# Start-up weight loading: more staging buffers, new stage assignment and earlier load slots

A Trainium2 kernel in raw Bass, reviewed for correctness before it was run.

## The reference

~~~python
import numpy as np
import jax
import jax.numpy as jnp
def _softmax(x, axis=-1):
    return jax.nn.softmax(x, axis=axis)
def _gelu(x):
    return jax.nn.gelu(x, approximate=True)
def _silu(x):
    return jax.nn.silu(x)
def _sigmoid(x):
    return jax.nn.sigmoid(x)
def _layernorm(x, axis=-1, eps=1e-05):
    m = jnp.mean(x, axis=axis, keepdims=True)
    v = jnp.var(x, axis=axis, keepdims=True)
    return (x - m) / jnp.sqrt(v + eps)
def _scatter_add(tgt, idx, src, axis=0):
    return tgt.at[idx].add(src)
def _segment_sum(src, seg, n):
    return jax.ops.segment_sum(src, seg, n)
kernel_name = 'mk_decoder_postln_d1_seqx_r4_de9041'
def setup_inputs(seed: int=0):
    np.random.seed(seed)
    _w = jnp.asarray
    def _rec_inputs():
        import jax
        import jax.numpy as jnp
        _rk = jax.random.key(seed)
        x = -0.0002928 + 1 * jax.random.normal(jax.random.fold_in(_rk, 1), (64, 128, 256), jnp.float32)
        _lenS = 128 - jax.random.randint(jax.random.fold_in(_rk, 7), (64,), 0, max(1, 128 // 4) + 1, jnp.int32)
        _lenS2 = 128 - jax.random.randint(jax.random.fold_in(_rk, 8), (64,), 0, max(1, 128 // 4) + 1, jnp.int32)
        _ctx_1024P = jax.random.normal(jax.random.fold_in(_rk, 11), (64, 16, 256), jnp.float32)
        _ctx_1024c = jax.random.dirichlet(jax.random.fold_in(_rk, 511), 0.3 * jnp.ones((16,), jnp.float32), (64, 128))
        _ctx_1024t = jnp.einsum('bsk,bkd->bsd', _ctx_1024c, _ctx_1024P)
        _ctx_1024t = _ctx_1024t * jax.lax.rsqrt(jnp.mean(jnp.square(_ctx_1024t)) + 1e-12) * 0.953939
        ctx_1024 = -1.39393e-06 + 0.999914 * (_ctx_1024t + 0.3 * jax.random.normal(jax.random.fold_in(_rk, 611), (64, 128, 256), jnp.float32))
        return (x, ctx_1024)
    x, ctx_1024 = _rec_inputs()
    def _L0_attn_setup():
        import jax, jax.numpy as jnp
        import numpy as np
        import math
        B, T, E, H, DQ, NB, MAXLEN = (4, 256, 256, 16, 64, 10, 256)
        NEG = -1000000000.0
        def _attn_forward(X, Wq, bq, Wk, Wv, Wproj, bproj, Wr, br, b_nd):
            b, t, e = X.shape
            maxlen = b_nd.shape[1]
            nb = b_nd.shape[0]
            h = H
            dq = Wq.shape[1] // h
            Q = (X @ Wq + bq).reshape(b, t, h, dq).transpose(0, 2, 1, 3)
            K = (X @ Wk).reshape(b, t, h, dq).transpose(0, 2, 1, 3)
            V = (X @ Wv).reshape(b, t, h, dq).transpose(0, 2, 1, 3)
            R = (X @ Wr + br).reshape(b, t, h, nb).transpose(0, 2, 1, 3)
            d = jnp.arange(t)[:, None] - jnp.arange(t)[None, :]
            valid = (d >= 0) & (d < maxlen)
            bias = jnp.where(valid, 0.0, NEG).astype(jnp.float32)
            D_ntT = jnp.where(valid[None, :, :], b_nd[:, jnp.clip(d, 0, maxlen - 1)], 0.0)
            extra = jnp.einsum('bhtn,ntp->bhtp', R, D_ntT)
            logits = jnp.einsum('bhtd,bhpd->bhtp', Q, K) / math.sqrt(dq) + bias + extra
            W = jax.nn.softmax(logits, axis=-1)
            A = jnp.einsum('bhtp,bhpd->bhtd', W, V)
            A = A.transpose(0, 2, 1, 3).reshape(b, t, h * dq)
            return A @ Wproj + bproj
        key = jax.random.key(seed)
        k = jax.random.split(key, 10)
        X = jax.random.normal(k[0], (B, T, E), jnp.float32)
        Wq = jax.random.normal(k[1], (E, H * DQ), jnp.float32) * (0.1 / math.sqrt(E))
        bq = jnp.zeros((H * DQ,), jnp.float32)
        Wk = jax.random.normal(k[2], (E, H * DQ), jnp.float32) * (0.2 / math.sqrt(E))
        Wv = jax.random.normal(k[3], (E, H * DQ), jnp.float32) * (1.0 / math.sqrt(E))
        Wproj = jax.random.normal(k[4], (H * DQ, E), jnp.float32) * (1.0 / math.sqrt(H * DQ))
        bproj = jnp.zeros((E,), jnp.float32)
        Wr = jax.random.normal(k[5], (E, H * NB), jnp.float32) * (0.1 / math.sqrt(E))
        br = jnp.zeros((H * NB,), jnp.float32)
        b_nd = jax.random.normal(k[6], (NB, MAXLEN), jnp.float32) * 0.2
        return dict(X=X, Wq=Wq, bq=bq, Wk=Wk, Wv=Wv, Wproj=Wproj, bproj=bproj, Wr=Wr, br=br, b_nd=b_nd)
    _L0_attn_all = _L0_attn_setup()
    _L0_attn_in = {k: v for k, v in _L0_attn_all.items() if k in ('Wq', 'bq', 'Wk', 'Wv', 'Wproj', 'bproj', 'Wr', 'br', 'b_nd')}
    del _L0_attn_all
    def _L0_xattn_setup():
        import jax, jax.numpy as jnp
        import numpy as np
        HEADS = 16
        NEG = -1000000000.0
        key = jax.random.key(seed)
        ks = jax.random.split(key, 7)
        B, T, C = (2, 512, 256)
        s = 1.0 / np.sqrt(C)
        return {'q': jax.random.normal(ks[0], (B, T, C), jnp.float32), 'k': jax.random.normal(ks[1], (B, T, C), jnp.float32), 'v': jax.random.normal(ks[2], (B, T, C), jnp.float32), 'Wq': jax.random.normal(ks[3], (C, C), jnp.float32) * s, 'Wk': jax.random.normal(ks[4], (C, C), jnp.float32) * s, 'Wv': jax.random.normal(ks[5], (C, C), jnp.float32) * s, 'Wo': jax.random.normal(ks[6], (C, C), jnp.float32) * s}
    _L0_xattn_all = _L0_xattn_setup()
    _L0_xattn_in = {k: v for k, v in _L0_xattn_all.items() if k in ('Wq', 'Wk', 'Wv', 'Wo')}
    del _L0_xattn_all
    def _L0_ffn_setup():
        import jax, jax.numpy as jnp
        import numpy as np
        E = 8
        TOP_K = 2
        H = 256
        I = 128
        B, S = (2, 512)
        def _moe_forward(hidden_states, w_gate, w_fc, w_proj):
            b, s, h = hidden_states.shape
            x = hidden_states.reshape(-1, h)
            T = x.shape[0]
            router_logits = x @ w_gate.T
            topk_vals, topk_idx = jax.lax.top_k(router_logits, TOP_K)
            router_weights = jax.nn.softmax(topk_vals.astype(jnp.float32), axis=-1).astype(x.dtype)
            gates = jnp.zeros((T, E), x.dtype).at[jnp.arange(T)[:, None], topk_idx].add(router_weights)
            hmid = jax.nn.gelu(jnp.einsum('th,eih->tei', x, w_fc), approximate=False)
            y = jnp.einsum('tei,ehi->teh', hmid, w_proj)
            out = jnp.einsum('teh,te->th', y, gates)
            return out.reshape(b, s, h)
        key = jax.random.key(seed)
        k0, k1, k2, k3 = jax.random.split(key, 4)
        std = 0.02
        return {'hidden_states': jax.random.normal(k0, (B, S, H), dtype=jnp.float32), 'w_gate': jax.random.normal(k1, (E, H), dtype=jnp.float32) * std, 'w_fc': jax.random.normal(k2, (E, I, H), dtype=jnp.float32) * std, 'w_proj': jax.random.normal(k3, (E, H, I), dtype=jnp.float32) * (std / np.sqrt(48.0))}
    _L0_ffn_all = _L0_ffn_setup()
    _L0_ffn_in = {k: v for k, v in _L0_ffn_all.items() if k in ('w_gate', 'w_fc', 'w_proj')}
    del _L0_ffn_all
    return {'x': x, 'ctx_1024': ctx_1024, 'L0_attn_Wq': _L0_attn_in['Wq'], 'L0_attn_bq': _L0_attn_in['bq'], 'L0_attn_Wk': _L0_attn_in['Wk'], 'L0_attn_Wv': _L0_attn_in['Wv'], 'L0_attn_Wproj': _L0_attn_in['Wproj'], 'L0_attn_bproj': _L0_attn_in['bproj'], 'L0_attn_Wr': _L0_attn_in['Wr'], 'L0_attn_br': _L0_attn_in['br'], 'L0_attn_b_nd': _L0_attn_in['b_nd'], 'L0_xattn_Wq': _L0_xattn_in['Wq'], 'L0_xattn_Wk': _L0_xattn_in['Wk'], 'L0_xattn_Wv': _L0_xattn_in['Wv'], 'L0_xattn_Wo': _L0_xattn_in['Wo'], 'L0_ffn_w_gate': _L0_ffn_in['w_gate'], 'L0_ffn_w_fc': _L0_ffn_in['w_fc'], 'L0_ffn_w_proj': _L0_ffn_in['w_proj']}
def reference(x, ctx_1024, L0_attn_Wq, L0_attn_bq, L0_attn_Wk, L0_attn_Wv, L0_attn_Wproj, L0_attn_bproj, L0_attn_Wr, L0_attn_br, L0_attn_b_nd, L0_xattn_Wq, L0_xattn_Wk, L0_xattn_Wv, L0_xattn_Wo, L0_ffn_w_gate, L0_ffn_w_fc, L0_ffn_w_proj):
    import jax
    import jax.numpy as jnp
    def _L0_attn_ref(X, Wq, bq, Wk, Wv, Wproj, bproj, Wr, br, b_nd):
        import jax, jax.numpy as jnp
        import numpy as np
        import math
        B, T, E, H, DQ, NB, MAXLEN = (4, 256, 256, 16, 64, 10, 256)
        NEG = -1000000000.0
        def _attn_forward(X, Wq, bq, Wk, Wv, Wproj, bproj, Wr, br, b_nd):
            b, t, e = X.shape
            maxlen = b_nd.shape[1]
            nb = b_nd.shape[0]
            h = H
            dq = Wq.shape[1] // h
            Q = (X @ Wq + bq).reshape(b, t, h, dq).transpose(0, 2, 1, 3)
            K = (X @ Wk).reshape(b, t, h, dq).transpose(0, 2, 1, 3)
            V = (X @ Wv).reshape(b, t, h, dq).transpose(0, 2, 1, 3)
            R = (X @ Wr + br).reshape(b, t, h, nb).transpose(0, 2, 1, 3)
            d = jnp.arange(t)[:, None] - jnp.arange(t)[None, :]
            valid = (d >= 0) & (d < maxlen)
            bias = jnp.where(valid, 0.0, NEG).astype(jnp.float32)
            D_ntT = jnp.where(valid[None, :, :], b_nd[:, jnp.clip(d, 0, maxlen - 1)], 0.0)
            extra = jnp.einsum('bhtn,ntp->bhtp', R, D_ntT)
            logits = jnp.einsum('bhtd,bhpd->bhtp', Q, K) / math.sqrt(dq) + bias + extra
            W = jax.nn.softmax(logits, axis=-1)
            A = jnp.einsum('bhtp,bhpd->bhtd', W, V)
            A = A.transpose(0, 2, 1, 3).reshape(b, t, h * dq)
            return A @ Wproj + bproj
        return _attn_forward(X, Wq, bq, Wk, Wv, Wproj, bproj, Wr, br, b_nd)
    def _L0_xattn_ref(q, k, v, Wq, Wk, Wv, Wo):
        import jax, jax.numpy as jnp
        import numpy as np
        HEADS = 16
        NEG = -1000000000.0
        B, T, C = q.shape
        h = HEADS
        dk = C // h
        def proj(x, W):
            return (x @ W.T).reshape(B, T, h, dk).transpose(0, 2, 1, 3)
        qh, kh, vh = (proj(q, Wq), proj(k, Wk), proj(v, Wv))
        scale = jnp.asarray(dk, q.dtype) ** 0.5
        scores = jnp.einsum('bhqd,bhkd->bhqk', qh / scale, kh)
        causal = jnp.tril(jnp.ones((T, T), dtype=bool))
        scores = jnp.where(causal[None, None], scores, jnp.asarray(NEG, scores.dtype))
        attn = jax.nn.softmax(scores, axis=-1)
        out = jnp.einsum('bhqk,bhkd->bhqd', attn, vh)
        concat = out.transpose(0, 2, 1, 3).reshape(B, T, C)
        return concat @ Wo.T
    def _L0_ffn_ref(hidden_states, w_gate, w_fc, w_proj):
        import jax, jax.numpy as jnp
        import numpy as np
        E = 8
        TOP_K = 2
        H = 256
        I = 128
        B, S = (2, 512)
        def _moe_forward(hidden_states, w_gate, w_fc, w_proj):
            b, s, h = hidden_states.shape
            x = hidden_states.reshape(-1, h)
            T = x.shape[0]
            router_logits = x @ w_gate.T
            topk_vals, topk_idx = jax.lax.top_k(router_logits, TOP_K)
            router_weights = jax.nn.softmax(topk_vals.astype(jnp.float32), axis=-1).astype(x.dtype)
            gates = jnp.zeros((T, E), x.dtype).at[jnp.arange(T)[:, None], topk_idx].add(router_weights)
            hmid = jax.nn.gelu(jnp.einsum('th,eih->tei', x, w_fc), approximate=False)
            y = jnp.einsum('tei,ehi->teh', hmid, w_proj)
            out = jnp.einsum('teh,te->th', y, gates)
            return out.reshape(b, s, h)
        return _moe_forward(hidden_states, w_gate, w_proj=w_proj, w_fc=w_fc)
    x = _layernorm(x + _L0_attn_ref(x, L0_attn_Wq, L0_attn_bq, L0_attn_Wk, L0_attn_Wv, L0_attn_Wproj, L0_attn_bproj, L0_attn_Wr, L0_attn_br, L0_attn_b_nd), axis=-1)
    x = _layernorm(x + _L0_xattn_ref(x, ctx_1024, ctx_1024, L0_xattn_Wq, L0_xattn_Wk, L0_xattn_Wv, L0_xattn_Wo), axis=-1)
    x = _layernorm(x + _L0_ffn_ref(x, L0_ffn_w_gate, L0_ffn_w_fc, L0_ffn_w_proj), axis=-1)
    return x
_drawn_inputs = setup_inputs
def setup_inputs(seed=0):
    import zlib
    import numpy as np
    out = dict(_drawn_inputs(seed))
    spreads = {'L0_attn_bq': (0.0, 0.8), 'L0_attn_bproj': (0.0, 0.1), 'L0_attn_br': (0.0, 0.8)}
    factors = {'L0_attn_Wq': 8.0,
     'L0_attn_Wk': 8.0,
     'L0_attn_Wr': 6.348,
     'L0_attn_b_nd': 4.462,
     'L0_ffn_w_gate': 8.0,
     'L0_ffn_w_fc': 8.0,
     'L0_ffn_w_proj': 8.0}
    for name, (base, spread) in spreads.items():
        noise = np.random.default_rng([zlib.crc32(name.encode()), seed]).standard_normal(out[name].shape)
        drawn = base * np.exp(spread * noise) if base else spread * noise
        out[name] = jnp.asarray(drawn.astype(out[name].dtype))
    for name, factor in factors.items():
        out[name] = (out[name] * factor).astype(out[name].dtype)
    return out
~~~

## The kernel before

This version passed the check below.

Parts that the change does not touch are left out, as marked.

~~~python
from contextlib import ExitStack
import concourse.bass as bass
from concourse import mybir
F32 = mybir.dt.float32
F32R = mybir.dt.float32r
U32 = mybir.dt.uint32
ALU = mybir.AluOpType
ACT = mybir.ActivationFunctionType
P = 128
BIG = 1.0e9
EPS = 1e-5
FILL = [
    ([], [("MOT", 0, -3), ("WO", 0, -2)]),
    ([("Q", 2, 0), ("WON", 0, -2)], [("LN3", 0, -3), ("QX", 0, -1), ("WOT", 0, -2)]),
    ([("K", 2, 0), ("LN2", 0, -2)], [("V", 2, 0), ("X2T", 0, -2), ("X2L", 0, -2)]),
    ([("Q", 3, 0)], [("KX", 0, -1), ("RT", 0, -2)]),
    ([("K", 3, 0), ("GX", 0, -2)], [("V", 3, 0), ("XS", 0, 1), ("GA", 0, -2)]),
    ([], [("VX", 0, -1), ("R", 0, 1), ("GATE", 0, -2)]),
    ([("Q", 0, 1), ("RS", 0, 1)], [("K", 0, 1), ("GT", 0, -2)]),
    ([("R", 1, 1), ("X1C", 0, -1)], [("V", 0, 1), ("C", 0, 1), ("RS", 1, 1)]),
    ([("C", 1, 1), ("WP", 0, 0)], [("R", 2, 1), ("C", 2, 1), ("RS", 2, 1)]),
    ([("C", 3, 1)], [("R", 3, 1), ("C", 4, 1), ("RS", 3, 1)]),
    ([("C", 5, 1), ("WP", 1, 0), ("FC", 0, -2)],
     [("FC", 1, -2), ("WPN", 0, 0), ("GB", 0, -2), ("FC", 2, -2), ("HG", 0, -2), ("FC", 3, -2), ("WPT", 0, 0)]),
    ([("GB", 1, -2), ("LN1", 0, 0)], [("HG", 1, -2), ("Q", 1, 1), ("X1T", 0, 0), ("X1L", 0, 0)]),
    ([("GB", 2, -2)], [("MO", 0, -2), ("C", 6, 1), ("HG", 2, -2)]),
    ([("GB", 3, -2), ("K", 1, 1)], [("MO", 1, -2), ("C", 7, 1), ("HG", 3, -2)]),
    ([("V", 1, 1), ("CS", 0, 0)], [("MO", 2, -2)]),
    ([], [("MO", 3, -2), ("MON", 0, -2)]),
]
SLOTS = len(FILL)
BANKED = {"Q": 4, "K": 4, "V": 4, "R": 4, "C": 8, "X1T": 1, "QX": 1, "KX": 1, "VX": 1,
          "WO": 1, "X2T": 1, "RT": 1, "GT": 1, "FC": 4, "GB": 4}
BANK_ORDER = [it for a, b in FILL for it in a + b if it[0] in BANKED]
BANK = {(w, n): j % 2 for j, (w, n, _) in enumerate(BANK_ORDER)}
def decoder_kernel(nc, x, x_t, ctx_t, wq, bq, wk, wv, wproj, bproj, wr, br, b_diag,
                   xwq_t, xwk_t, xwv_t, xwo_t, wg_t, wfc_t, wpj_t, consts, out):
    B, T, E = x.shape
    NG = B // 2
    HD = wq.shape[1]
    H = 16
    DQ = HD // H
    NB = b_diag.shape[0] // 12
    NE, I = wfc_t.shape[1], wfc_t.shape[2]
    XD = E // H
    KC = E // P
    N2 = 2 * T
    LO_ROW = 32
    GR = LO_ROW + NE
    RW = 4 * NB
    R3 = 3 * RW
    ROW = 4 * T + T
    assert T == P and E == 2 * P and DQ == 64 and XD == 16 and I == P and NE == 8 and R3 <= P
    scratch = nc.dram_tensor("bias_scratch", [8, T * ROW], F32, kind="Internal").ap()
    with ExitStack() as es:
        def sb(name, cols, dt=F32, parts=P):
            return es.enter_context(nc.sbuf_tensor(name, [parts, cols], dt))
        def ps(name):
            return es.enter_context(nc.psum_tensor(name, [P, 512], F32))
        def sem(name):
            return es.enter_context(nc.semaphore(name))
        def pair(name, width):
            return sb(name + "_hi", width, F32R), sb(name + "_lo", width, F32R)
        wq_s, wk_s, wv_s = (pair(n, KC * HD) for n in ("wq_s", "wk_s", "wv_s"))
        xwq_s, xwk_s, xwv_s = (pair(n, KC * E) for n in ("xwq_s", "xwk_s", "xwv_s"))
        wr_s = pair("wr_s", KC * 4 * R3)
        wfc_s, wpj_s = pair("wfc_s", KC * NE * I), pair("wpj_s", NE * E)
        wg_s = sb("wg_s", KC * 2 * NE, F32R)
        wp_s = sb("wp_s", (HD // P) * E)
        wo_s = sb("wo_s", KC * E)
        bq_s = sb("bq_s", HD // P)
        br_s = sb("br_s", 4)
        bproj_s = sb("bproj_s", E)
        toep = sb("toep", 4 * T, F32R)
        const = sb("const", consts.shape[1])
        ident, cmask, xmask = const[:, 0:P], const[:, P:2 * P], const[:, 2 * P:3 * P]
        pick, halfpow, iota8 = const[:, 3 * P:3 * P + 6], const[:, 3 * P + 6:3 * P + 8], const[:, 3 * P + 8:3 * P + 16]
        one_r = sb("one_r", NE, F32R, GR)
        raw = sb("raw", KC * N2)
        xt = pair("xt", KC * N2)
        ct = pair("ct", KC * N2)
        qkv = sb("qkv", 2 * 1024)
        q_t, v_s = qkv[:, 0:1024], qkv[:, 1024:2048]
        k_t = [sb(f"k_t{j}", 1024) for j in range(2)]
        at = sb("at", 8 * N2)
        r_st = [sb(f"r_st{j}", N2, F32R) for j in range(2)]
        c_s = [sb(f"c_s{j}", 4 * T) for j in range(2)]
        bias = [sb(f"bias{j}", 4 * T) for j in range(3)]
        prob = [sb(f"prob{j}", 4 * T) for j in range(2)]
        prob_t = [sb(f"prob_t{j}", 4 * T) for j in range(2)]
        low = [sb(f"low{j}", 4) for j in range(2)]
        total = [sb(f"total{j}", 4) for j in range(2)]
        inv = [sb(f"inv{j}", 4) for j in range(2)]
        xn = sb("xn", 2 * E)
        y = sb("y", 2 * E)
        r_f = y[:, 0:N2]
        stat = sb("stat", 2 * 6)
        mv = sb("mv", 2 * 2)
        rstd = [sb(f"rstd{n}", 4) for n in (1, 2, 3)]
        x1 = sb("x1", 2 * E)
        x1_old = sb("x1_old", 2 * E)
        x1_t = pair("x1_t", KC * N2)
        qx = sb("qx", KC * N2)
        kx = [sb(f"kx{j}", KC * N2) for j in range(2)]
        vx = sb("vx", 2 * H * 2 * XD)
        ax = sb("ax", KC * N2)
        x2 = sb("x2", 2 * E)
        x2_t = pair("x2_t", KC * N2)
        logit = sb("logit", 2 * NE)
        top = sb("top", 2 * 8)
        topi = sb("topi", 2 * 8, U32)
        topf = sb("topf", 2 * 8)
        gsc = sb("gsc", 8)
        gate_1, gate_2 = sb("gate_1", 2 * NE), sb("gate_2", 2 * NE)
        gate = sb("gate", 2 * GR)
        g_t = sb("g_t", N2, F32R, GR)
        hg = [sb(f"hg{j}", 2 * N2, F32R) for j in range(3)]
        hg_hi, hg_lo = [hg[0], hg[1], x2_t[0]], [hg[2], x2_t[1]]
        S = [ps("ps_s0"), ps("ps_s1")]
        TP = [ps("ps_t0"), ps("ps_t1")]
        AV = ps("ps_av")
        FB = [ps("ps_f0"), ps("ps_f1")]
        MOB = ps("ps_mo")
        pe = {w: sem(f"pe_{w}") for w in list(BANKED) + ["WP", "MO"]}
        ev = {w: sem(f"ev_{w}") for w in list(BANKED) + ["WP", "MO"]}
        scores = {h: sem(f"scores_{h}") for h in "AB"}
        masked = {h: sem(f"masked_{h}") for h in "AB"}
        exped = {h: sem(f"exped_{h}") for h in "AB"}
        inved = {h: sem(f"inved_{h}") for h in "AB"}
        normed = {h: sem(f"normed_{h}") for h in "AB"}
        turned = {h: sem(f"turned_{h}") for h in "AB"}
        prob_out = {h: sem(f"prob_out_{h}") for h in "AB"}
        summed = {h: sem(f"summed_{h}") for h in "AB"}
        av_out = {h: sem(f"av_out_{h}") for h in "AB"}
        x_split, x_split_lo = sem("x_split"), sem("x_split_lo")
        c_split, c_split_lo = sem("c_split"), sem("c_split_lo")
        r_rounded = sem("r_rounded")
        x1t_hi, x2t_hi = sem("x1t_hi"), sem("x2t_hi")
        xn_ready, x1_kept = sem("xn_ready"), sem("x1_kept")
        stats_ready = [sem(f"stats_ready{n}") for n in (1, 2, 3)]
        rstd_ready = [sem(f"rstd_ready{n}") for n in (1, 2, 3)]
        ln_done = [sem(f"ln_done{n}") for n in (1, 2, 3)]
        tops_ready, gexp_ready, gate_ready = sem("tops_ready"), sem("gexp_ready"), sem("gate_ready")
        gate_copied = sem("gate_copied")
        h_hi, h_lo = sem("h_hi"), sem("h_lo")
        ld_xt, ld_xn, ld_ct, st_out = sem("ld_xt"), sem("ld_xn"), sem("ld_ct"), sem("st_out")
        bias_w = [sem(f"bias_w{k}") for k in range(8)]
        bias_r = [sem(f"bias_r{k}") for k in range(8)]
        ld_w = [sem(f"ld_w{j}") for j in range(4)]
        w_hi, w_lo = sem("w_hi"), sem("w_lo")
        ld_const, ld_br, ld_bq, ld_toep = sem("ld_const"), sem("ld_br"), sem("ld_bq"), sem("ld_toep")
        ld_wp, ld_wo, ld_bproj = sem("ld_wp"), sem("ld_wo"), sem("ld_bproj")
        const_pool, const_dve = sem("const_pool"), sem("const_dve")
        pad_w = sem("pad_w")
        dve_passed, pool_passed, sp_passed, te_passed = (sem(f"{e}_passed") for e in ("dve", "pool", "sp", "te"))
        ev_rs = sem("ev_rs")
        rt_chain, ga_chain = sem("rt_chain"), sem("ga_chain")
        ln_chain = [sem(f"ln_chain{n}") for n in (1, 2, 3)]
        eps_added = [sem(f"eps_added{n}") for n in (1, 2, 3)]
        def live(g):
            return not isinstance(g, int) or 0 <= g < NG
        def need(eng, s, value):
            if not isinstance(value, int) or value > 0:
                eng.wait_ge(s, value)
        def passed(eng, mark):
            eng.sem_inc(mark, 1)
        def heads_at(i, k):
            if k >= SLOTS:
                i, k = i + 1, k - SLOTS
            if k < 0:
                i, k = i - 1, k + SLOTS
            g = i if k < 8 else i - 1
            return ("A" if k < 8 else "B", g, k % 8) if live(g) else None
        def heads_before(i, k, d):
            k -= d
            while True:
                got = heads_at(i, k)
                if got or not isinstance(i, int):
                    return got
                k -= 8
                if 16 * i + k < 0:
                    return None
                while k < 0:
                    i, k = i - 1, k + SLOTS
        def rounds(eng, one_round):
            for i in (-1, 0, 1, 2):
                one_round(i)
            with eng.Fori(3, NG - 1) as i:
                one_round(i)
            for i in (NG - 1, NG, NG + 1, NG + 2):
                one_round(i)
        def chunks(src, halves, cols, factor):
            return [(src[k * P:(k + 1) * P], [t[:, k * cols:(k + 1) * cols] for t in halves], factor) for k in range(KC)]
        def whole(src, halves, cols, factor):
            return [(src.rearrange("(k p) n -> p k n", p=P),
                     [t[:, :].rearrange("p (k n) -> p k n", k=KC) for t in halves], factor)]
        split_w = whole(wr, wr_s, 4 * R3, 1.0)
        split_w += chunks(wq, wq_s, HD, -1.0 / 8.0) + chunks(wk, wk_s, HD, 1.0) + chunks(wv, wv_s, HD, 1.0)
        EARLY = len(split_w)
        split_w += whole(xwq_t, xwq_s, E, -1.0 / 4.0) + whole(xwk_t, xwk_s, E, 1.0) + whole(xwv_t, xwv_s, E, 1.0)
        split_w += [(wg_t.rearrange("(k p) n -> p k n", p=P),
                     [wg_s[:, :].rearrange("p (k d n) -> p k d n", k=KC, d=2)[:, :, d, :] for d in range(2)], 1.0)]
        split_w += chunks(wfc_t.rearrange("p e i -> p (e i)"), wfc_s, NE * I, 1.0)
        split_w += [(wpj_t.rearrange("p e n -> p (e n)")[:, j * 1024:(j + 1) * 1024],
                     [t[:, j * 1024:(j + 1) * 1024] for t in wpj_s], 1.0) for j in range(NE * E // 1024)]
        NW = len(split_w)
        stages = [at[:, 0:1024], at[:, 1024:2048], qkv[:, 0:1024], qkv[:, 1024:2048]]
        def stage_of(n):
            return (0, 1, 2, 3, 0, 1, 0)[n] if n < EARLY else (n - EARLY + 1) % 2
        def stage(n):
            shape = split_w[n][1][0].shape
            cols = shape[1] * (shape[2] if len(shape) == 3 else 1)
            flat = stages[stage_of(n)][:, 0:cols]
            return flat.rearrange("p (k n) -> p k n", k=KC) if len(shape) == 3 else flat
        def loads_before(n):
            return sum(stage_of(j) == stage_of(n) for j in range(n + 1))
        load_slot = {n: 0 if n < EARLY else 6 if n < EARLY + 2 else n - EARLY + 5 for n in range(1, NW)}
        split_slot = {n: 4 + (n - 1) // 2 if n < EARLY else n - EARLY + 7 for n in range(1, NW)}
        x_g = x.rearrange("(g s) t e -> g t s e", s=2)
        out_g = out.rearrange("(g s) t e -> g t s e", s=2)
        xt_g = x_t.rearrange("(k p) (g n) -> g p k n", p=P, n=N2)
        ct_g = ctx_t.rearrange("(k p) (g n) -> g p k n", p=P, n=N2)
        block = es.enter_context(nc.Block())
        @block.sync
        def _(sp):
            def load(n):
                before = [j for j in range(n) if stage_of(j) == stage_of(n)]
                if before:
                    sp.wait_ge(w_lo, before[-1] + 1)
                sp.dma_start(stage(n), split_w[n][0]).then_inc(ld_w[stage_of(n)], 16)
            load(0)
            sp.dma_start(const[:, :], consts[:, :]).then_inc(ld_const, 16)
            sp.dma_start(br_s[0:R3, :], br[:, :]).then_inc(ld_br, 16)
            sp.dma_start(bq_s[:, :], bq[:, :]).then_inc(ld_bq, 16)
            sp.wait_ge(const_pool, 2)
            sp.dma_start(c_s[0][0:R3, :], b_diag[:, :]).then_inc(ld_toep, 16)
            sp.dma_start(scratch[:, :].rearrange("k (t w) -> t k w", w=ROW)[:, :, 4 * T:ROW],
                         c_s[1][:, 0:T].unsqueeze(1).to_broadcast([P, 8, T])).then_inc(pad_w, 16)
            def one_round(i):
                for k in range(SLOTS):
                    if k == 4 and live(i):
                        need(sp, st_out, 16 * (i - 2))
                        sp.dma_start(xn[:, :].rearrange("p (s e) -> p s e", s=2), x_g[i]).then_inc(ld_xn, 16)
                    if k == 0 and live(i + 1):
                        need(sp, c_split, i)
                        need(sp, c_split_lo, i)
                        sp.dma_start(raw[:, :].rearrange("p (k n) -> p k n", k=KC), xt_g[i + 1]).then_inc(ld_xt, 16)
                    if k == 6 and live(i):
                        need(sp, x_split, i + 2 if live(i + 1) else NG)
                        need(sp, x_split_lo, i + 2 if live(i + 1) else NG)
                        sp.dma_start(raw[:, :].rearrange("p (k n) -> p k n", k=KC), ct_g[i]).then_inc(ld_ct, 16)
                    for what, n, off in FILL[k][0] + FILL[k][1]:
                        if what == "C" and live(i + off):
                            need(sp, ev["C"], 8 * (i + off) + n + 1)
                            passed(sp, sp_passed)
                            need(sp, bias_r[n], 16 * (i + off))
                            if isinstance(i, int) and i + off == 0 and n == 0:
                                sp.wait_ge(pad_w, 16)
                            sp.dma_start(scratch[n, :].rearrange("(t w) -> t w", w=ROW)[:, 0:4 * T],
                                         c_s[n % 2][:, :]).then_inc(bias_w[n], 16)
                    if isinstance(i, int) and i == -1:
                        for n in range(1, NW):
                            if load_slot[n] == k:
                                load(n)
                        if k == 0:
                            sp.dma_start(wp_s[:, :].rearrange("p (c n) -> p c n", n=E),
                                         wproj.rearrange("(c p) n -> p c n", p=P)).then_inc(ld_wp, 16)
                            sp.dma_start(wo_s[:, :].rearrange("p (c n) -> p c n", n=E),
                                         xwo_t.rearrange("(c p) n -> p c n", p=P)).then_inc(ld_wo, 16)
                            sp.dma_start(bproj_s[:, :], bproj.rearrange("(a n) -> a n", a=1).to_broadcast([P, E])).then_inc(ld_bproj, 16)
                    g, m = (i, k + 3) if k < 5 else (i + 1, k - 13)
                    if (k < 5 or k >= 13) and live(g):
                        sp.wait_ge(bias_w[m], 16 * (g + 1))
                        passed(sp, sp_passed)
                        need(sp, masked["A"], 32 * g + 4 * (m - 3) + 4 if m >= 3 else 32 * g)
                        sp.dma_start(bias[m % 3][:, :],
                                     scratch[m, T - 1:T - 1 + T * (ROW - 1)].rearrange("(t w) -> t w", w=ROW - 1)[:, 0:4 * T]
                                     ).then_inc(bias_r[m], 16)
                    if k == 2 and live(i - 3):
                        sp.wait_ge(ln_done[2], i - 2)
                        sp.dma_start(out_g[i - 3], xn[:, :].rearrange("p (s e) -> p s e", s=2)).then_inc(st_out, 16)
            rounds(sp, one_round)
            sp.wait_ge(st_out, 16 * NG)
        @block.tensor
        def _(te):
            te.wait_ge(const_dve, 7)
            te.wait_ge(const_pool, 6)
            te.wait_ge(ld_const, 16)
            first_use = {"R": 1, "Q": 3, "K": 5, "V": 7}
            users = [None, None]
            def free_bank(i, what, n):
                b = BANK[(what, n)]
                if users[b] is not None:
                    w, m, g = users[b]
                    need(te, ev[w], BANKED[w] * g + m + 1)
                return FB[b]
            def three(out_ap, stationary, moving, first, last):
                nc.tensor.matmul(out_ap, stationary(0), moving(0), start=first, stop=False)
                nc.tensor.matmul(out_ap, stationary(0), moving(1), start=False, stop=False)
                return nc.tensor.matmul(out_ap, stationary(1), moving(0), start=False, stop=last)
            def cols(t, k, n):
                return t[:, k * n:(k + 1) * n]
            def item(i, what, n, off):
                g = i + off
                if not live(g):
                    return
                if isinstance(i, int) and g == 0 and n == 0:
                    if what in first_use:
                        te.wait_ge(w_lo, first_use[what])
                    elif what == "WP":
                        te.wait_ge(ld_wp, 16)
                    elif what in ("QX", "KX", "VX"):
                        te.wait_ge(w_lo, NW)
                        te.wait_ge(ld_wo, 16)
                if what == "MO":
                    te.wait_ge(h_hi, 4 * g + n + 1)
                    te.wait_ge(h_lo, 4 * g + n + 1)
                    if n == 0:
                        te.wait_ge(ev["WP"], i + 1 if live(i) else NG)
                    h = (hg_hi[n % 3], hg_lo[n % 2])
                    for e in range(2):
                        for s in range(2):
                            for a, b in ((0, 0), (0, 1), (1, 0)):
                                last = nc.tensor.matmul(
                                    MOB[:, s * E:(s + 1) * E], h[a][:, e * N2 + s * T:e * N2 + (s + 1) * T],
                                    cols(wpj_s[b], 2 * n + e, E), start=(n == 0 and e == 0 and s == 0 and a == 0 and b == 0),
                                    stop=(n == 3 and e == 1 and a == 1), skip_group_check=True)
                    last.then_inc(pe["MO"], 1)
                    return
                if what == "WP":
                    te.wait_ge(av_out["A"], 8 * g + 7 + n)
                    if n == 0:
                        need(te, ev["MO"], g - 2)
                    for c in range(8):
                        last = nc.tensor.matmul(MOB[:, n * E:(n + 1) * E], at[:, c * N2 + n * T:c * N2 + (n + 1) * T],
                                                wp_s[:, c * E:(c + 1) * E], start=c == 0, stop=c == 7)
                    if n == 1:
                        last.then_inc(pe["WP"], 1)
                    return
                if what not in BANKED:
                    return
                F = free_bank(i, what, n)
                if what in "QK":
                    if n == 0:
                        te.wait_ge(x_split_lo, g + 1)
                    w = wq_s if what == "Q" else wk_s
                    for j in range(2):
                        c = 2 * n + j
                        for k in range(KC):
                            last = three(F[:, j * N2:(j + 1) * N2],
                                         lambda a: w[a][:, k * HD + c * P:k * HD + (c + 1) * P],
                                         lambda a: cols(xt[a], k, N2), k == 0, k == KC - 1)
                elif what == "V":
                    for s in range(2):
                        for k in range(KC):
                            last = three(F[:, s * 256:(s + 1) * 256],
                                         lambda a: xt[a][:, k * N2 + s * T:k * N2 + (s + 1) * T],
                                         lambda a: wv_s[a][:, k * HD + n * 256:k * HD + (n + 1) * 256], k == 0, k == KC - 1)
                elif what == "R":
                    te.wait_ge(x_split_lo, g + 1)
                    for k in range(KC):
                        last = three(F[0:R3, 0:N2],
                                     lambda a: wr_s[a][:, (k * 4 + n) * R3:(k * 4 + n + 1) * R3],
                                     lambda a: cols(xt[a], k, N2), k == 0, k == KC - 1)
                elif what == "C":
                    hb, s = n // 2, n % 2
                    te.wait_ge(ev_rs, 4 * g + hb + 1)
                    last = nc.tensor.matmul(F[:, :], r_st[hb % 2][0:R3, s * T:(s + 1) * T], toep[0:R3, :],
                                            start=True, stop=True)
                elif what in ("X1T", "X2T"):
                    src, done = (x1, ln_done[0]) if what == "X1T" else (x2, ln_done[1])
                    te.wait_ge(done, g + 1)
                    for k in range(KC):
                        for s in range(2):
                            last = nc.tensor.transpose(F[:, k * N2 + s * T:k * N2 + (s + 1) * T],
                                                       src[:, s * E + k * P:s * E + (k + 1) * P], ident[:, :])
                elif what in ("QX", "KX"):
                    if what == "QX":
                        te.wait_ge(ev["X1T"], g + 1)
                    else:
                        te.wait_ge(c_split_lo, g + 1)
                    w, mov = (xwq_s, x1_t) if what == "QX" else (xwk_s, ct)
                    for c in range(KC):
                        for k in range(KC):
                            last = three(F[:, c * N2:(c + 1) * N2],
                                         lambda a: w[a][:, k * E + c * P:k * E + (c + 1) * P],
                                         lambda a: cols(mov[a], k, N2), k == 0, k == KC - 1)
                elif what == "VX":
                    te.wait_ge(c_split_lo, g + 1)
                    for s in range(2):
                        for k in range(KC):
                            last = three(F[:, s * E:(s + 1) * E],
                                         lambda a: ct[a][:, k * N2 + s * T:k * N2 + (s + 1) * T],
                                         lambda a: cols(xwv_s[a], k, E), k == 0, k == KC - 1)
                elif what == "WO":
                    te.wait_ge(av_out["B"], 8 * g + 8)
                    for s in range(2):
                        for c in range(KC):
                            last = nc.tensor.matmul(F[:, s * E:(s + 1) * E], ax[:, c * N2 + s * T:c * N2 + (s + 1) * T],
                                                    cols(wo_s, c, E), start=c == 0, stop=c == KC - 1)
                elif what == "RT":
                    te.wait_ge(ev["X2T"], g + 1)
                    for s in range(2):
                        for k in range(KC):
                            nc.tensor.matmul(F[:, 2 * s * NE:2 * (s + 1) * NE], x2_t[0][:, k * N2 + s * T:k * N2 + (s + 1) * T],
                                             wg_s[:, 2 * k * NE:2 * (k + 1) * NE], start=k == 0, stop=False,
                                             skip_group_check=True)
                            last = nc.tensor.matmul(F[:, 2 * s * NE:(2 * s + 1) * NE],
                                                    x2_t[1][:, k * N2 + s * T:k * N2 + (s + 1) * T],
                                                    wg_s[:, 2 * k * NE:(2 * k + 1) * NE], start=False, stop=k == KC - 1,
                                                    skip_group_check=True)
                elif what == "GT":
                    te.wait_ge(gate_ready, 2 * g + 2)
                    passed(te, te_passed)
                    for s in range(2):
                        last = nc.tensor.transpose(F[0:GR, s * T:(s + 1) * T], gate[:, s * GR:(s + 1) * GR], ident[:, :])
                elif what == "GB":
# ... lines 418 to 430 left out
            def score(i, k):
# ... lines 432 to 445 left out
                for h in range(4):
# ... lines 447 to 449 left out
                    else:
                        r = 32 * hb
                        col = (h // 2) * N2 + s * T
                        lhs, rhs = qx[r:r + 32, col:col + T], kx[h % 2][r:r + 32, col:col + T]
                    last = nc.tensor.matmul(S[k % 2][:, h * T:(h + 1) * T], lhs, rhs, start=True, stop=True)
                last.then_inc(scores[kind], 1)
# ... lines 456 to 510 left out
        def _(act):
            def split_high(n):
                _, (high, _), f = split_w[n]
                act.wait_ge(ld_w[stage_of(n)], 16 * loads_before(n))
                nc.scalar.activation(high, stage(n), ACT.Copy, scale=f).then_inc(w_hi, 1)
            split_high(0)
# ... lines 517 to 519 left out
            def item(i, what, n, off):
# ... lines 521 to 523 left out
                F = FB[BANK[(what, n)]] if what in BANKED else None
# ... lines 525 to 555 left out
                elif what == "QX":
                    act.wait_ge(pe["QX"], g + 1)
                    need(act, scores["B"], 8 * g)
                    nc.scalar.activation(qx[:, :], F[:, :], ACT.Copy).then_inc(ev["QX"], 1)
                elif what == "GX":
                    act.wait_ge(tops_ready, g + 1)
                    nc.scalar.activation(gsc[:, 2:4], gsc[:, 0:2], ACT.Exp).then_inc(gexp_ready, 1)
                elif what == "FC":
                    act.wait_ge(pe["FC"], 4 * g + n + 1)
                    need(act, pe["WP"], (i + 1) if live(i) else NG)
                    nc.scalar.activation(at[:, n * 512:(n + 1) * 512], F[:, :], ACT.Gelu).then_inc(ev["FC"], 1)
            def exps(i, k):
                got = heads_at(i, k)
# ... lines 569 to 577 left out
            def av(i, k):
# ... lines 579 to 584 left out
                if kind == "A":
                    if m == 0:
                        need(act, pe["WP"], g)
                        if isinstance(i, int) and i == 0:
                            act.wait_ge(w_lo, NW)
                        need(act, h_lo, 4 * (g - 2))
                    dst = at[:, :].rearrange("p (c s t) -> p c s t", c=8, s=2)[:, 2 * hb:2 * hb + 2, s, :]
                    nc.scalar.activation(dst, AV[:, 0:2 * T].rearrange("p (c t) -> p c t", c=2), ACT.Copy).then_inc(av_out["A"], 1)
                else:
                    if m == 0:
                        need(act, pe["WO"], g)
                    r = 32 * hb
                    dst = ax[r:r + 32, :].rearrange("p (c s t) -> p c s t", c=2, s=2)[:, :, s, :]
                    nc.scalar.activation(dst, AV[r:r + 32, 0:2 * T].rearrange("p (c t) -> p c t", c=2), ACT.Copy).then_inc(av_out["B"], 1)
            def one_round(i):
                for k in range(SLOTS):
# ... lines 601 to 604 left out
                    if isinstance(i, int) and i == -1:
                        for n in range(1, NW):
                            if split_slot[n] == k:
                                split_high(n)
            rounds(act, one_round)
        @block.vector
        def _(dve):
# ... lines 612 to 651 left out
            def item(i, what, n, off):
# ... lines 653 to 655 left out
                F = FB[BANK[(what, n)]] if what in BANKED else None
# ... lines 657 to 711 left out
                elif what == "WON":
                    dve.wait_ge(pe["WO"], g + 1)
                    dve.wait_ge(x1_kept, g + 1)
                    need(dve, ln_done[0], i if live(i - 1) else NG)
                    norm_sum(y, FB[BANK[("WO", 0)]][:, :], x1_old[:, :], ev["WO"])
                elif what == "WOT":
                    need(dve, ln_done[2], g)
                    norm_stats(y, g, 1, ev["WO"])
                elif what == "LN2":
                    need(dve, ev["MO"], g)
                    norm_apply(x2, y, g, 1)
                elif what == "RT":
                    dve.wait_ge(pe["RT"], g + 1)
# ... lines 725 to 769 left out
                elif what == "GB":
                    dve.wait_ge(pe["GB"], 4 * g + n + 1)
                    dve.wait_ge(ev["FC"], 4 * g + n + 1)
                    h = at[:, n * 512:(n + 1) * 512]
                    nc.vector.tensor_tensor(h, h, F[:, :], ALU.mult).then_inc(ev["GB"], 1)
                elif what == "HG":
# ... lines 776 to 778 left out
                    need(dve, pe["MO"], 4 * g + n - 2)
                    h = at[:, n * 512:(n + 1) * 512]
                    nc.vector.tensor_copy(hg_hi[n % 3][:, :], h).then_inc(h_hi, 1)
                elif what == "MON":
                    dve.wait_ge(pe["MO"], 4 * g + 4)
                    dve.wait_ge(ev["WP"], i + 1 if live(i) else NG)
                    if not live(i):
                        dve.wait_ge(st_out, 16 * g)
                    norm_sum(xn, MOB[:, :], x2[:, :], ev["MO"])
                elif what == "MOT":
                    need(dve, ln_done[0], i if live(i - 1) else NG)
# ... lines 790 to 826 left out
            def one_round(i):
                for k in range(SLOTS):
# ... lines 829 to 835 left out
                    if isinstance(i, int) and i == -1:
                        for n in range(1, NW):
                            if split_slot[n] == k:
                                split_low(n)
            rounds(dve, one_round)
        @block.gpsimd
        def _(pool):
# ... lines 843 to 857 left out
            def item(i, what, n, off):
# ... lines 859 to 873 left out
                elif what == "X1C":
                    pool.wait_ge(ln_done[0], g + 1)
                    need(pool, ev["WO"], g)
                    passed(pool, pool_passed)
                    nc.gpsimd.tensor_scalar(x1_old[:, :], x1[:, :], 1.0, 1.0, ALU.mult, ALU.mult).then_inc(x1_kept, 1)
                elif what == "HG":
                    pool.wait_ge(h_hi, 4 * g + n + 1)
                    if n == 1:
                        pool.wait_ge(pe["FC"], 4 * g + 4)
                    need(pool, pe["MO"], 4 * g + n - 1)
                    h = at[:, n * 512:(n + 1) * 512]
                    nc.gpsimd.tensor_tensor(hg_lo[n % 2][:, :], h, hg_hi[n % 3][:, :].bitcast(F32),
                                            ALU.subtract).then_inc(h_lo, 1)
# ... lines 887 to 908 left out
def kernel(**inputs):
# ... lines 910 to 913 left out
    B, T, E = a["x"].shape
    NE = a["L0_ffn_w_gate"].shape[0]
# ... lines 916 to 931 left out
    thrice = lambda w: np.tile(w.reshape(w.shape[0], 4, 1, -1), (1, 1, 3, 1)).reshape(w.shape[0], -1)
# ... lines 933 to 947 left out
    aps = {k: nc.dram_tensor(f"in_{k}", v.shape, mybir.dt.from_np(v.dtype), kind="ExternalInput").ap() for k, v in arrays.items()}
    out = nc.dram_tensor("out", (B, T, E), F32, kind="ExternalOutput").ap()
# ... lines 950 to 953 left out
~~~

## The change

The prologue streams fifteen weight pieces through staging buffers, where ScalarE and VectorE split each into a high and a low part. The change adds four staging areas, borrowed from `ax`, `qx`, `x1_old` and `x2`, which stay idle until later rounds. The cross-attention and gate weights then have staging areas of their own instead of sharing the two halves of `at`. The FFN weights are also requested a few slots earlier, so that their transfers overlap the first projections.

~~~diff
--- before.py
+++ after.py
@@ -145,9 +145,9 @@
         h_hi, h_lo = sem("h_hi"), sem("h_lo")
         ld_xt, ld_xn, ld_ct, st_out = sem("ld_xt"), sem("ld_xn"), sem("ld_ct"), sem("st_out")
         bias_w = [sem(f"bias_w{k}") for k in range(8)]
         bias_r = [sem(f"bias_r{k}") for k in range(8)]
-        ld_w = [sem(f"ld_w{j}") for j in range(4)]
+        ld_w = [sem(f"ld_w{j}") for j in range(8)]
         w_hi, w_lo = sem("w_hi"), sem("w_lo")
         ld_const, ld_br, ld_bq, ld_toep = sem("ld_const"), sem("ld_br"), sem("ld_bq"), sem("ld_toep")
         ld_wp, ld_wo, ld_bproj = sem("ld_wp"), sem("ld_wo"), sem("ld_bproj")
         const_pool, const_dve = sem("const_pool"), sem("const_dve")
@@ -203,19 +203,19 @@
         split_w += chunks(wfc_t.rearrange("p e i -> p (e i)"), wfc_s, NE * I, 1.0)
         split_w += [(wpj_t.rearrange("p e n -> p (e n)")[:, j * 1024:(j + 1) * 1024],
                      [t[:, j * 1024:(j + 1) * 1024] for t in wpj_s], 1.0) for j in range(NE * E // 1024)]
         NW = len(split_w)
-        stages = [at[:, 0:1024], at[:, 1024:2048], qkv[:, 0:1024], qkv[:, 1024:2048]]
+        stages = [at[:, 0:1024], at[:, 1024:2048], qkv[:, 0:1024], qkv[:, 1024:2048], ax[:, :], qx[:, :], x1_old[:, :], x2[:, :]]
         def stage_of(n):
-            return (0, 1, 2, 3, 0, 1, 0)[n] if n < EARLY else (n - EARLY + 1) % 2
+            return (0, 1, 2, 3, 0, 1, 0, 4, 5, 6, 7, 1, 0, 1, 0)[n]
         def stage(n):
             shape = split_w[n][1][0].shape
             cols = shape[1] * (shape[2] if len(shape) == 3 else 1)
             flat = stages[stage_of(n)][:, 0:cols]
             return flat.rearrange("p (k n) -> p k n", k=KC) if len(shape) == 3 else flat
         def loads_before(n):
             return sum(stage_of(j) == stage_of(n) for j in range(n + 1))
-        load_slot = {n: 0 if n < EARLY else 6 if n < EARLY + 2 else n - EARLY + 5 for n in range(1, NW)}
+        load_slot = {n: 0 if n < EARLY + 4 else n - EARLY + 2 for n in range(1, NW)}
         split_slot = {n: 4 + (n - 1) // 2 if n < EARLY else n - EARLY + 7 for n in range(1, NW)}
         x_g = x.rearrange("(g s) t e -> g t s e", s=2)
         out_g = out.rearrange("(g s) t e -> g t s e", s=2)
         xt_g = x_t.rearrange("(k p) (g n) -> g p k n", p=P, n=N2)
~~~

## The check

The check is the build for the chip, then a run in the instruction-level simulator with its race detector on. The run must end, and the outputs must be finite and agree with the reference within bounds. The ways it can end:

A. it passes
B. a data race: two accesses to the same memory (SBUF, PSUM or DRAM) that nothing orders, a PSUM bank conflict among them
C. a semaphore race: a wait that different increments can meet, or an increment or clear that is not ordered with a wait and can change what the wait sees
D. deadlock or hang: instructions wait on each other for ever, whether the build finds the cycle, the simulator stops, or the run times out
E. NaN or inf turns up in an output or on the way
F. wrong values: finite, but they differ from the reference by more than the check allows
G. a read of memory that was never written or still holds another tile's data, or an access out of bounds
H. the build refuses the kernel: no space, an operand or instruction that the hardware rules do not allow, or a check of the builder such as low-precision accumulation
I. the chip stops the program with an error

## The review, before the run

**Pieces.** `split_w` holds `wr` (0), `wq` (1, 2), `wk` (3, 4), `wv` (5, 6), `xwq`/`xwk`/`xwv` (7, 8, 9), `wg` (10), `wfc` (11, 12) and `wpj` (13, 14). So `EARLY` is 7 and `NW` is 15, and the new tuple has 15 entries.

**Sizes.** Pieces 7–9 need 2·256 = 512 columns, and `ax`, `qx` and `x1_old` each have 512. Piece 10 needs 16 columns of `x2`. These fit.

**Borrowed buffers.** No visible code writes them in round -1.
- `qx` is first written by `QX` (offset -1, round 1), and `ax` by the B heads of group 0, also in round 1. ScalarE does both, after its `act.wait_ge(w_lo, NW)` in round 0.
- `x1_old` is written by the pool after `ln_done[0]`, which VectorE raises long after its splits.
- `x2` is written by VectorE's own `LN2`.
- A start-up memset of one of them in the omitted lines would be a race only if nothing ordered it before the staging load, and each is fully overwritten before use, so none is expected.

**Load counts.** `ld_w` grows to 8, and `loads_before` still counts per stage. Piece 11 is the third load of stage 1, so it waits for 48. The semaphores total about 130.

**Slots in round -1, the place that deserves the least trust.** `split_slot` is unchanged: pieces 9, 10, 11 and 12 are split in slots 9, 10, 11 and 12. The new `load_slot` puts loads 7–10 in slot 0 and loads 11, 12, 13 and 14 in slots 6, 7, 8 and 9. `load` blocks the whole sync queue with `sp.wait_ge(w_lo, before[-1] + 1)`:
- load 11 (slot 6): stage 1, previous user 5, `w_lo` ≥ 6, split in slot 6. Fine.
- load 12 (slot 7): stage 0, previous user 6, `w_lo` ≥ 7, split in slot 6. Fine.
- load 13 (slot 8): stage 1, previous user 11, `w_lo` ≥ 12, produced in slot **11**.
- load 14 (slot 9): stage 0, previous user 12, `w_lo` ≥ 13, produced in slot **12**.

In the old schedule every late load waited on a split of its own slot; load 13 stood in slot 11. Now the sync engine stops in slot 8 until the split engines finish slot 11.

**Does slot 11 need the sync engine's slots 9–10?** The same queue stores the C tiles: `sp.dma_start(scratch[n, :]..., c_s[n % 2][:, :]).then_inc(bias_w[n], 16)`. There are only two `c_s` buffers. In round -1, with offset 1 (group 0), C0 is in slot 7, C1 and C2 in slot 8, C3 and C4 in slot 9, and C5 in slot 10.

Within a slot the C stores precede the loads, so C0, C1 and C2 are stored before load 13 blocks. C3 can then refill `c_s[1]` after C1's store, and C4 can refill `c_s[0]` after C2's.

C5 in slot 10 must overwrite `c_s[1]`, which still holds C3. Its evacuation is in the omitted lines, but it has to wait for the C3 store, `bias_w[3]`. That store is issued in sync slot 9, behind load 13.

The evacuation reads PSUM, which the pool cannot reach (the Trainium skill, "PSUM — Partial Sum Buffer"). It therefore sits on ScalarE or VectorE, ahead of slot 11 in program order. Piece 11 needs both engines: `split_high(11)` on ScalarE, then `split_low(11)` on VectorE. Whichever engine holds C5, `w_lo` cannot reach 12.

**Cycle.** Load 13 waits for split 11. Split 11 follows the C5 evacuation. That evacuation waits for the C3 store, and the C3 store follows load 13 in the sync queue. Splits for slot 10 run after that slot's items, so `w_lo` should stop at 10. Faster DMA cannot break this, because the order is fixed by the programs.

**Numerics.** Scales, dtypes and PSUM groups are untouched.

A 2%, B 3%, C 1%, D 91%, E 0.5%, F 0.5%, G 1%, H 1%, I 0%.

Forecast: D

## The result

The version deadlocked.

~~~text
DeadlockException: Deadlock detected!
simulate(): machine quiescent with 27 timeline(s) still parked — deadlock:
  core 0 I-4477: parked on SemWait { wait: SyncWait { sync_type: semaphore, id: 101, ant_name: Some("pe_K"), wait_mode: sem_ge_imm, wait_value: Some(2), wait_reg: None }, receive_overhead_ns: 8 }
  core 0 I-4478: parked on DeviceAcquire { device: Engine { engine: Activation, component: WAIT_STAGE }, role: OTHER, parts: DeviceParts { mask: 65535, mode: 0 } }
  core 0 I-4480: parked on DeviceAcquire { device: Engine { engine: Activation, component: WAIT_STAGE }, role: OTHER, parts: DeviceParts { mask: 65535, mode: 0 } }
  core 0 I-4482: parked on DeviceAcquire { device: Engine { engine: Activation, component: WAIT_STAGE }, role: OTHER, parts: DeviceParts { mask: 65535, mode: 0 } }
  core 0 I-4484: parked on DeviceAcquire { device: Engine { engine: Activation, component: WAIT_STAGE }, role: OTHER, parts: DeviceParts { mask: 65535, mode: 0 } }
  core 0 I-4486: parked on DeviceAcquire { device: Engine { engine: Activation, component: WAIT_STAGE }, role: OTHER, parts: DeviceParts { mask: 65535, mode: 0 } }
  core 0 I-4488: parked on DeviceAcquire { device: Engine { engine: Activation, component: WAIT_STAGE }, role: OTHER, parts: DeviceParts { mask: 65535, mode: 0 } }
  core 0 I-4490: parked on DeviceAcquire { device: Engine { engine: Activation, component: WAIT_STAGE }, role: OTHER, parts: DeviceParts { mask: 65535, mode: 0 } }
  core 0 I-4492: parked on DeviceAcquire { device: Engine { engine: Activation, component: ISSUE_QUEUE }, role: OTHER, parts: DeviceParts { mask: 65535, mode: 0 } }
  core 0 I-4492: parked on DeviceAcquire { device: Engine { engine: Activation, component: WAIT_STAGE }, role: OTHER, parts: DeviceParts { mask: 65535, mode: 0 } }
  core 0 I-5940: parked on SemWait { wait: SyncWait { sync_type: semaphore, id: 183, ant_name: Some("bias_w3"), wait_mode: sem_ge_imm, wait_value: Some(16), wait_reg: None }, receive_overhead_ns: 7 }
  core 0 I-5942: parked on DeviceAcquire { device: Engine { engine: DVE, component: WAIT_STAGE }, role: OTHER, parts: DeviceParts { mask: 65535, mode: 0 } }
  core 0 I-5944: parked on DeviceAcquire { device: Engine { engine: DVE, component: WAIT_STAGE }, role: OTHER, parts: DeviceParts { mask: 65535, mode: 0 } }
  core 0 I-5946: parked on DeviceAcquire { device: Engine { engine: DVE, component: WAIT_STAGE }, role: OTHER, parts: DeviceParts { mask: 65535, mode: 0 } }
[cut]
~~~

## The repair

A later version passed the same check. Against the failing version:

~~~diff
--- before.py
+++ after.py
@@ -208,19 +208,19 @@
         def stage_of(n):
             return (0, 1, 2, 3, 0, 1, 0, 4, 5, 6, 7, 1, 0, 1, 0)[n]
         def stage(n):
             shape = split_w[n][1][0].shape
             cols = shape[1] * (shape[2] if len(shape) == 3 else 1)
             flat = stages[stage_of(n)][:, 0:cols]
             return flat.rearrange("p (k n) -> p k n", k=KC) if len(shape) == 3 else flat
         def loads_before(n):
             return sum(stage_of(j) == stage_of(n) for j in range(n + 1))
-        load_slot = {n: 0 if n < EARLY + 4 else n - EARLY + 2 for n in range(1, NW)}
+        load_slot = {n: 0 if n < EARLY + 4 else 6 if n < EARLY + 6 else n - 1 for n in range(1, NW)}
         split_slot = {n: 4 + (n - 1) // 2 if n < EARLY else n - EARLY + 7 for n in range(1, NW)}
         x_g = x.rearrange("(g s) t e -> g t s e", s=2)
         out_g = out.rearrange("(g s) t e -> g t s e", s=2)
         xt_g = x_t.rearrange("(k p) (g n) -> g p k n", p=P, n=N2)
         ct_g = ctx_t.rearrange("(k p) (g n) -> g p k n", p=P, n=N2)
         block = es.enter_context(nc.Block())
         @block.sync
         def _(sp):
             def load(n):
~~~

## Why

**The fault.** `load_slot` was changed to `0 if n < EARLY + 4 else n - EARLY + 2`, which puts load 13 in slot 8 of round -1. Its stage is 1, last used by piece 11. `sp.wait_ge(w_lo, before[-1] + 1)` therefore asks for `w_lo` ≥ 12, which needs `split_low(11)`. The unchanged `split_slot` puts that split in slot 11.

**Code order on the two engines.**
- Sync queue: within a slot the C stores come before the loads. Slot 8 holds the stores of C1 and C2, then load 13. The store of C3 comes in slot 9, behind load 13.
- VectorE: the evacuation of C5 is in slot 10, and `split_low(11)` follows in slot 11.

**The cycle.** `c_s` has two buffers, so C5 refills `c_s[1]`, which C3 filled before it. The evacuation must wait for C3's store, signalled by `.then_inc(bias_w[n], 16)`. For group 0 that is `bias_w3` ≥ 16, the wait printed at I-5940; the entries after it are parked on DVE's `WAIT_STAGE`.

So load 13 waits for split 11, which follows the C5 evacuation. That evacuation waits for the C3 store, which stands behind load 13. By the listed slots VectorE has split pieces 0 to 9, so `w_lo` stands at 10.

**The Activation entry.** `pe_K` ≥ 2 matches `("K", 1, 1)` of slot 13. ScalarE does not wait for `w_lo` in its splits, so it can run that far. The bank alternation gives C5 and C6 the same bank, so TensorE would stop at C6 in slot 12 and never reach that K. This is a consequence of the cycle, not its cause.

**The repair.** The one changed line is `6 if n < EARLY + 6 else n - 1`.
- Load 13 moves to slot 12, after split 11 in slot 11, and still before its own split in slot 13.
- Load 14 moves to slot 13, after split 12 in slot 12.
- C3's store in slot 9 and C5's in slot 10 are now issued before either wait.

This cures the order; no wait is removed. Load 11 stays in slot 6. Moving load 12 from slot 7 to 6 has nothing to do with the fault, since its wait, `w_lo` ≥ 7, is met by slot 6's splits. The extra stages, the `stage_of` tuple and the eight `ld_w` semaphores survive in the passing version, so they were not the cause.

**Not settled.** The sync engine's own parked entry is not in the printed part of the message, and the C evacuation and `split_low` bodies are left out. That load 13 is what holds the queue follows from program order. By the visible lines, load 14 in slot 9 would not alone close a cycle, because C6 needs only C4's store, which precedes it. A version with only load 13 moved was not run.

## On a chip

A chip would hang too: the cycle is made of each engine's program order and semaphore waits, and no transfer speed breaks it. The Trainium skill, "DMA: Bandwidth & Descriptors", says a DMA's semaphore wait is held on the issuing sequencer before dispatch, and "Debugging Trainium Hangs" lists unsatisfiable semaphore waits as a cause of hangs that end in an execution timeout. No chip run is shown.

## The review in hindsight

The forecast was right, and so was the cause. The deciding step was to set the new `load_slot` beside the unchanged `split_slot` ("previous user 11, `w_lo` ≥ 12, produced in slot **11**"). It then asked whether anything up to slot 11 needs what the sync queue does after slot 8.

The two `c_s` buffers and the C entries of `FILL` gave the answer, C5 waiting for `bias_w[3]`, and the run printed exactly that wait.

The review left open whether ScalarE or VectorE evacuates C5, since those lines are left out, and argued that the cycle closes either way. The run points to VectorE. The review's figure of 10 for the last value of `w_lo` fits the parked wait, though no printed line shows the counter.

## What to carry to other kernels

When a load is issued earlier on an in-order queue, compare the slot of its blocking wait with the slot that produces the awaited value. If the wait comes first, list everything the same queue does between the two, and check whether the producer, or anything before it on its engine, needs one of those. Extra staging buffers do not remove the wait of a load whose own stage is still reused: here loads 13 and 14 still shared stages with 11 and 12.
